# A change to a kernel

A Trainium2 kernel in raw Bass. Each change is traced through the code before it is run; then its result is given, and at the end why.

## The inputs

From the reference program:

~~~python
kernel_name = 'mk_audio_tower_d1_tok_aud1d768_r4_21a514'
~~~

The reference program's inputs, by name, type and shape:

~~~text
x: float32 [64, 4000]
L0_tok_conv_w0: float32 [128, 1, 10]
L0_tok_ln_g0: float32 [128]
L0_tok_ln_b0: float32 [128]
L0_tok_conv_w1: float32 [128, 128, 3]
L0_tok_ln_g1: float32 [128]
L0_tok_ln_b1: float32 [128]
L0_tok_conv_w2: float32 [128, 128, 3]
L0_tok_ln_g2: float32 [128]
L0_tok_ln_b2: float32 [128]
L0_tok_conv_w3: float32 [128, 128, 3]
L0_tok_ln_g3: float32 [128]
L0_tok_ln_b3: float32 [128]
L0_tok_conv_w4: float32 [128, 128, 3]
L0_tok_ln_g4: float32 [128]
L0_tok_ln_b4: float32 [128]
L0_tok_conv_w5: float32 [128, 128, 2]
L0_tok_ln_g5: float32 [128]
L0_tok_ln_b5: float32 [128]
L0_tok_conv_w6: float32 [128, 128, 2]
L0_tok_ln_g6: float32 [128]
L0_tok_ln_b6: float32 [128]
L0_tok_fln_g: float32 [128]
L0_tok_fln_b: float32 [128]
L0_tok_proj_w: float32 [128, 192]
L0_tok_proj_b: float32 [192]
L0_attn_w_qkv: float32 [576, 192]
L0_attn_w_proj: float32 [192, 192]
L0_attn_b_proj: float32 [192]
L0_ffn_router_w: float32 [192, 8]
L0_ffn_w_gate: float32 [8, 192, 192]
L0_ffn_w_up: float32 [8, 192, 192]
L0_ffn_w_down: float32 [8, 192, 192]
L0_ffn_ws_gate: float32 [192, 768]
L0_ffn_ws_up: float32 [192, 768]
L0_ffn_ws_down: float32 [768, 192]
L0_ffn_sg_w: float32 [192, 1]
L0_ffn_sg_b: float32 [1]
~~~

## The kernel

This version passes the check below. Parts that the changes do not touch are left out, as marked.

~~~python
from contextlib import ExitStack
from math import sqrt
import numpy as np
import concourse.bass as bass
from concourse import mybir
ALU = mybir.AluOpType
ACT = mybir.ActivationFunctionType
F32 = mybir.dt.float32
BF16 = mybir.dt.bfloat16
I32 = mybir.dt.int32
U32 = mybir.dt.uint32
AX = mybir.AxisListType
P = 128
BATCH, SAMPLES = 64, 4000
CH = 128
K0, STRIDE0 = 10, 5
CENTRE_EPS = 1e-5
RSQRT_GUESS = float(0x5F3759DF)
GROUP = 8
ROUND = 2 * GROUP
ROUNDS = BATCH // ROUND
POS0, ROW0 = 800, 802
SLICES = 8
SL = POS0 // SLICES
XROW = SAMPLES + STRIDE0
PARTS = 3
class Layer:
    def __init__(self, n, taps, pos, row, per_chunk, chunks, slot_chunks):
        self.n, self.taps, self.pos, self.row = n, taps, pos, row
        self.per_chunk = per_chunk
        self.chunks = chunks
        self.cols = per_chunk * pos
        self.w = self.cols // 4
        self.first_tap = slot_chunks
L1 = Layer(1, 3, 400, 402, 1, 8, 0)
L2 = Layer(2, 3, 200, 202, 2, 4, 3)
L3 = Layer(3, 3, 100, 102, 4, 2, 6)
L4 = Layer(4, 3, 50, 50, 8, 4, 9)
L5 = Layer(5, 2, 24, 24, 16, 2, 12)
L6 = Layer(6, 2, 12, 12, 16, 2, 14)
LAYERS = {x.n: x for x in (L1, L2, L3, L4, L5, L6)}
TAPS = 16
TOK = BATCH * L6.pos
TT = TOK // P
SEQ = L6.pos
D, HEADS, DH = 192, 12, 16
KD = D // 96
LANDMARKS = 64
PADS = LANDMARKS - SEQ
PINV_ITERS = 6
EXPERTS, HID, SHID = 8, 192, 768
class Steps:
    def __init__(self, eng, sem):
        self.eng, self.sem, self.base, self.n = eng, sem, 0, 0
    def done(self, ins):
        ins.then_inc(self.sem, 1)
        self.n += 1
    def settle(self):
        self.eng.wait_ge(self.sem, self.base + self.n)
    def at(self, base):
        self.base, self.n = base, 0
def newton_rsqrt(nc, steps, v, y, t, u):
    steps.done(nc.vector.tensor_scalar(y.bitcast(I32), v.bitcast(I32), -0.5, RSQRT_GUESS, ALU.mult, ALU.add))
    for _ in range(3):
        steps.settle()
        steps.done(nc.vector.tensor_tensor(t, v, y, ALU.mult))
        steps.settle()
        steps.done(nc.vector.scalar_tensor_tensor(out=u, in0=t, scalar=-0.5, in1=y, op0=ALU.mult, op1=ALU.mult))
        steps.settle()
        steps.done(nc.vector.scalar_tensor_tensor(out=y, in0=u, scalar=1.5, in1=y, op0=ALU.add, op1=ALU.mult))
    steps.settle()
def round_plan(last):
    order = []
    def conv(l, s, p, *between):
        order.append(("half", l, s, p))
        for step in between:
            step()
        order.append(("conv", l, s, p))
    def step(what, l, s, p=0):
        return lambda: order.append((what, l, s, p))
    var = lambda l, s, p: step("var", l, s, p)
    norm = lambda l, s: step("norm", l, s)
    rows = lambda l, s: step("rows", l, s)
    def scale(l, s, *chunks):
        def add():
            for c in chunks:
                order.append(("scale", l, s, c))
                if c % 2:
                    order.append(("gelu", l, s, c // 2))
        return add
    def first(s, a, b):
        for p in range(a, b):
            if not last:
                order.append(("first", 0, s, p))
    def prep(a, b):
        for k in range(a, b):
            if not last:
                order.append(("prep", 0, 0, k))
    conv(1, 0, 0)
    prep(0, 2)
    conv(1, 0, 1, var(1, 0, 0))
    prep(2, 5)
    conv(1, 0, 2, var(1, 0, 1))
    prep(5, 11)
    conv(1, 0, 3, var(1, 0, 2))
    prep(11, 12)
    conv(1, 1, 0, var(1, 0, 3), norm(1, 0))
    prep(12, 13)
    conv(1, 1, 1, var(1, 1, 0), rows(1, 0), scale(1, 0, 0, 1))
    scale(1, 0, 2, 3)()
    prep(13, 14)
    conv(1, 1, 2, var(1, 1, 1), scale(1, 0, 4, 5))
    scale(1, 0, 6, 7)()
    conv(1, 1, 3, var(1, 1, 2))
    conv(2, 0, 0, var(1, 1, 3), norm(1, 1))
    conv(2, 0, 1, var(2, 0, 0), rows(1, 1), scale(1, 1, 0, 1))
    scale(1, 1, 2, 3)()
    conv(2, 1, 0, scale(1, 1, 4, 5), var(2, 0, 1), norm(2, 0))
    scale(1, 1, 6, 7)()
    conv(2, 1, 1, rows(2, 0), scale(2, 0, 0, 1), var(2, 1, 0))
    scale(2, 0, 2, 3)()
    conv(3, 0, 0, var(2, 1, 1), norm(2, 1))
    first(0, 0, 4)
    rows(2, 1)()
    scale(2, 1, 0, 1)()
    var(3, 0, 0)()
    norm(3, 0)()
    scale(2, 1, 2, 3)()
    first(0, 4, 6)
    conv(3, 1, 0, rows(3, 0), scale(3, 0, 0, 1))
    first(0, 6, 8)
    if not last:
        var(3, 1, 0)()
        norm(3, 1)()
        first(1, 0, 8)
        rows(3, 1)()
        scale(3, 1, 0, 1)()
        return counted(order)
    conv(4, 0, 0, var(3, 1, 0), norm(3, 1))
    conv(4, 0, 1, var(4, 0, 0), rows(3, 1), scale(3, 1, 0, 1))
    conv(4, 1, 0, var(4, 0, 1), norm(4, 0))
    conv(4, 1, 1, rows(4, 0), scale(4, 0, 0, 1), var(4, 1, 0))
    scale(4, 0, 2, 3)()
    conv(5, 0, 0, var(4, 1, 1), norm(4, 1))
    rows(4, 1)()
    scale(4, 1, 0, 1)()
    var(5, 0, 0)()
    norm(5, 0)()
    scale(4, 1, 2, 3)()
    conv(5, 1, 0, rows(5, 0), scale(5, 0, 0, 1))
    conv(6, 0, 0, var(5, 1, 0), norm(5, 1))
    rows(5, 1)()
    scale(5, 1, 0, 1)()
    var(6, 0, 0)()
    norm(6, 0)()
    conv(6, 1, 0, rows(6, 0), scale(6, 0, 0, 1))
    var(6, 1, 0)()
    norm(6, 1)()
    rows(6, 1)()
    scale(6, 1, 0, 1)()
    return counted(order)
def counted(order):
    n = dict.fromkeys(("pair", "half", "conv", "var", "norm", "rows", "scale", "gelu", "first", "prep"), 0)
    out = []
    for what, l, s, p in order:
        out.append((what, l, s, p, dict(n)))
        n[what] += 1
        n["pair"] += what in ("conv", "first")
    return out, n
class Origin:
    def __init__(self, rounds, per):
        self.pair = ROUND + per["pair"] * rounds
        self.conv, self.sets = per["conv"] * rounds, per["norm"] * rounds
        self.scale, self.gelu = per["scale"] * rounds, per["gelu"] * rounds
def number_of(plan, what, layer, slot, p, kind):
    return next(n[kind] for a, b, c, d, n in plan if (a, b, c, d) == (what, layer, slot, p))
def gelus_before(plan, layer, slot):
    return {p: n["gelu"] for what, l, s, p, n in plan if (what, l, s) == ("gelu", layer, slot)}
def conv_tower(nc, io, res, top):
    body, per = round_plan(False)
    last, _ = round_plan(True)
    PRE = ROUND
    sem = lambda n: top.enter_context(nc.semaphore(n))
    x_in = sem("x_in")
    w_in = sem("w_in")
    s_const = sem("s_const")
    s_w0 = sem("s_w0")
    w0_in = sem("w0_in")
    weights_ready = sem("weights_ready")
    parts_ready = sem("parts_ready")
    parts_out = sem("parts_out")
    win_in = sem("win_in")
    y_ready = sem("y_ready")
    y_copied = sem("y_copied")
    y_taken = sem("y_taken")
    var_read = sem("var_read")
    var_done = sem("var_done")
    rstd_ready = sem("rstd_ready")
    rstd_turned = sem("rstd_turned")
    rows_ready = sem("rows_ready")
    bc_ready = sem("bc_ready")
    scaled = sem("scaled")
    gelu_done = sem("gelu_done")
    steps_sem = sem("steps_sem")
    ident, h6, lnp = res["ident"], res["h6"], res["lnp"]
    with ExitStack() as ctx:
        sb = lambda n, s, d=F32: ctx.enter_context(nc.sbuf_tensor(n, s, d))
        ps = ctx.enter_context(nc.psum_tensor("ps", [P, 8, 512], F32))
        ypair = [ps[:, 0:2, :], ps[:, 2:4, :]]
        spread = [ps[:, 4, :], ps[:, 5, :]]
        var_ps = ps[:, 6, :]
        rows_ps = ps[:, 7, :].bitcast(BF16)
        h0 = sb("h0", [P, 2, GROUP, ROW0])
        h1 = sb("h1", [P, 2, GROUP, L1.row])
        h2 = sb("h2", [P, 2, GROUP, L2.row])
        h3 = sb("h3", [P, ROUNDS, 2, GROUP, L3.row])
        h4 = sb("h4", [P, BATCH, L4.row])
        h5 = sb("h5", [P, BATCH, L5.row])
        sq = sb("sq", [P, 2, 2, 400])
        win = sb("win", [PARTS * PARTS * K0, ROUND * POS0], BF16)
        w = sb("w", [P, TAPS, CH])
        wmean = sb("wmean", [P, TAPS])
        w0 = sb("w0", [P, K0])
        w0_parts = sb("w0_parts", [K0, PARTS, CH], BF16)
        w0_rest = sb("w0_rest", [K0, CH])
        w0_stack = sb("w0_stack", [PARTS * PARTS * K0, CH], BF16)
        w0_pairs = sb("w0_pairs", [P, K0, K0])
        gram = sb("gram", [P, K0, K0])
        averager = sb("averager", [P, P])
        pick = sb("pick", [96, 8, P], BF16)
        ident16 = sb("ident16", [P, P], BF16)
        xs = sb("xs", [P, STRIDE0 * (SL + 1)])
        u = sb("u", [P, K0, SL])
        scaled_win = sb("scaled_win", [P, K0, SL])
        parts = sb("parts", [P, PARTS, K0, SL], BF16)
        v0, r0, t0, t1 = (sb(n, [P, SL]) for n in ("v0", "r0", "t0", "t1"))
        vs, rs, ts, us, rest = (sb(n, [100, 2, 32]) for n in ("vs", "rs", "ts", "us", "rest"))
        rparts = sb("rparts", [100, 2, 4, 96], BF16)
        rows = sb("rows", [96, 2, 400], BF16)
        windows_dram = nc.dram_tensor("windows_dram", [ROUNDS, PARTS * K0, ROUND * POS0], BF16, kind="Internal").ap()
        xwin = xs[:, :].rearrange("p (t k) -> p k t", k=STRIDE0)
        tap = lambda k: xwin[:, k % STRIDE0, k // STRIDE0:k // STRIDE0 + SL]
        def chunk(l, slot, c, r):
            L = LAYERS[l]
            a, n = c * L.per_chunk, L.per_chunk
            if l >= 4:
                a += slot * BATCH // 2
            if l <= 2:
                return (h1, h2)[l - 1][:, slot, a:a + n, 0:L.pos]
            if l == 3:
                return h3[:, bass.ds(r, 1), slot, a:a + n, 0:L.pos].rearrange("p o b t -> p (o b) t")
            if l == 4:
                return h4[:, a:a + n, 0:L.pos]
            if l == 5:
                return h5[:, a:a + n, 0:L.pos]
            return h6[:, :].rearrange("p (b t) -> p b t", t=L.pos)[:, a:a + n, :]
        def source(l, slot, c, t):
            L = LAYERS[l]
            a, n = c * L.per_chunk, L.per_chunk
            if l >= 4:
                a += slot * BATCH // 2
            cut = slice(t, t + 2 * L.pos - 1, 2)
            if l <= 3:
                return (h0, h1, h2)[l - 1][:, slot, a:a + n, cut]
            if l == 4:
                return h3[:, :, :, :, :].rearrange("p r s b t -> p (r s b) t")[:, a:a + n, cut]
            return (h4, h5)[l - 5][:, a:a + n, cut]
        def for_rounds(eng, run):
            run(body, 0, Origin(0, per))
            with eng.Fori(1, ROUNDS - 1) as r:
                run(body, r, Origin(r, per))
            run(last, ROUNDS - 1, Origin(ROUNDS - 1, per))
        def joined(l, s, p, r):
            L = LAYERS[l]
            a, n = 2 * p * L.per_chunk, 2 * L.per_chunk
            if l >= 4:
                a += s * BATCH // 2
            if l <= 2:
                return (h1, h2)[l - 1][:, s, a:a + n, 0:L.pos]
            if l == 3:
                return h3[:, bass.ds(r, 1), s, a:a + n, 0:L.pos].rearrange("p o b t -> p (o b) t")
            if l == 4:
                return h4[:, a:a + n, 0:L.pos]
            if l == 5:
                return h5[:, a:a + n, 0:L.pos]
            return h6[:, :].rearrange("p (b t) -> p b t", t=L.pos)[:, a:a + n, :]
        with nc.Block() as block:
            @block.sync
            def _(sp):
                def samples(r):
                    b0 = ROUND * r
                    src = io["x"][bass.ds(b0, ROUND), :]
                    lanes = bass.AP(src.tensor, src.offset, [[XROW, ROUND], [STRIDE0 * SL, SLICES], [1, STRIDE0 * (SL + 1)]])
                    sp.dma_start(xs[:, :], lanes).then_inc(x_in, 16)
                def windows(r, more):
                    sp.wait_ge(parts_ready, r + 1)
                    if more:
                        samples(r + 1)
                    scratch = windows_dram[bass.ds(r, 1), :, :].rearrange("o k c -> (o k) c")
                    sp.dma_start(scratch.rearrange("k (l t) -> l k t", t=SL),
                                 parts[:, :, :, :].rearrange("p a k t -> p (a k) t")).then_inc(parts_out, 16)
                    sp.wait_ge(parts_out, 16 * (r + 1))
                    return scratch
                def back(scratch):
                    for a in range(PARTS):
                        sp.dma_start(win[a * PARTS * K0:(a + 1) * PARTS * K0, :], scratch).then_inc(win_in, 16)
                samples(0)
                sp.dma_start(w0[:, :], io["w0"]).then_inc(w_in, 16)
                sp.dma_start(lnp[:, :], io["lnp"]).then_inc(w_in, 16)
                sp.dma_start(w[:, :, :], io["w"]).then_inc(w_in, 16)
                sp.wait_ge(s_w0, 5)
                for a in range(PARTS):
                    for b in range(PARTS):
                        row = (a * PARTS + b) * K0
                        sp.dma_start(w0_stack[row:row + K0, :], w0_parts[:, a, :]).then_inc(w0_in, 16)
                back(windows(0, True))
                def middle(r):
                    scratch = windows(r, True)
                    sp.wait_ge(y_ready, PRE + per["pair"] * (r - 1))
                    back(scratch)
                with sp.Fori(1, ROUNDS - 1) as r:
                    middle(r)
                scratch = windows(ROUNDS - 1, False)
                sp.wait_ge(y_ready, PRE + per["pair"] * (ROUNDS - 2))
                back(scratch)
            @block.gpsimd
            def _(pool):
                pool.memset(averager[:, :], 1.0 / CH).then_inc(s_const, 1)
                pool.memset(ident[:, :], 0.0).then_inc(s_const, 1)
                pool.memset(ident16[:, :], 0.0).then_inc(s_const, 1)
                pool.memset(pick[:, :, :], 0.0).then_inc(s_const, 1)
                pool.memset(rparts[:, :, :, :], 0.0).then_inc(s_const, 1)
                pool.memset(h0[:, :, :, POS0:ROW0], 0.0).then_inc(s_const, 1)
                pool.memset(h1[:, :, :, L1.pos:L1.row], 0.0).then_inc(s_const, 1)
                pool.memset(h2[:, :, :, L2.pos:L2.row], 0.0).then_inc(s_const, 1)
                pool.memset(h3[:, :, :, :, L3.pos:L3.row], 0.0).then_inc(s_const, 1)
                pool.wait_ge(s_const, 4)
                for m in (ident, ident16):
                    pool.affine_select(out=m[:, :], in_=m[:, :], compare_op=ALU.not_equal, fill=1.0, base=0,
                                       pattern=[[-1, P]], channel_multiplier=1).then_inc(s_const, 1)
                for a in range(PARTS):
                    if a:
                        pool.wait_ge(s_const, 11 + a)
                    pool.affine_select(out=pick[:, :, :], in_=pick[:, :, :], compare_op=ALU.not_equal, fill=1.0,
                                       base=-32 * a, pattern=[[-1, 8], [0, P]], channel_multiplier=1).then_inc(s_const, 1)
            CONSTS = 14
            @block.tensor
            def _(pe):
                pe.wait_ge(s_const, CONSTS)
                pe.wait_ge(w_in, 48)
                pe.matmul(spread[0][:, 0:K0], averager[:, :], w0[:, :], start=True, stop=True).then_inc(s_w0, 1)
                pe.wait_ge(s_w0, 3)
                pe.matmul(spread[1][:, 0:K0 * K0], averager[:, :], w0_pairs[:, :, :], start=True, stop=True).then_inc(s_w0, 1)
                pe.transpose(ps[0:K0, 6, 0:CH], w0[:, :], ident[:, :]).then_inc(weights_ready, 1)
                def first(b, bank):
                    for h in range(2):
                        mm = pe.matmul(ypair[bank][:, h, 0:400], w0_stack[:, :],
                                       win[:, b * POS0 + h * 400:b * POS0 + h * 400 + 400], start=True, stop=True)
                    mm.then_inc(y_ready, 1)
                pe.wait_ge(w0_in, 16 * PARTS * PARTS)
                pe.wait_ge(win_in, 48)
                for b in range(PRE):
                    if b >= 2:
                        pe.wait_ge(y_taken, b - 1)
                    first(b, b % 2)
                pe.wait_ge(weights_ready, 2)
                def run(plan, r, o):
                    pairs = ["first", "first"] + [x[0] for x in plan if x[0] in ("conv", "first")]
                    for what, l, s, p, n in plan:
                        L, pair, bank = LAYERS.get(l), n["pair"], n["pair"] % 2
                        if what in ("half", "first"):
                            if pairs[pair] == "first":
                                pe.wait_ge(y_taken, o.pair + pair - 1)
                            else:
                                pe.wait_ge(y_copied, o.conv + n["conv"] - (pairs[pair + 1] == "conv"))
                        if what == "first":
                            if n["first"] == 0:
                                pe.wait_ge(win_in, 48 * (r + 2))
                            first(s * GROUP + p, bank)
                        elif what in ("half", "conv"):
                            c = int(what == "conv")
                            if l == 1:
                                batch = 2 * p + c
                                at = (GROUP * s + batch if isinstance(r, int) and r == 0 else
                                      o.pair - per["pair"] + number_of(body, "first", 0, s, batch, "pair"))
                                pe.wait_ge(y_taken, at + 1)
                            elif l == 4:
                                behind = 0 if (s, p) < (1, 1) else gelus_before(plan, 3, 1)[0] + 1
                                pe.wait_ge(gelu_done, o.gelu + behind)
                            else:
                                done = gelus_before(plan, l - 1, s)
                                pe.wait_ge(gelu_done, o.gelu + done[min(2 * p + c, max(done))] + 1)
                            out = ypair[bank][:, c, 0:L.cols].rearrange("p (b t) -> p b t", t=L.pos)
                            for t in range(L.taps):
                                mm = pe.matmul(out, w[:, L.first_tap + t, :], source(l, s, 2 * p + c, t),
                                               start=(t == 0), stop=(t == L.taps - 1))
                            if c:
                                mm.then_inc(y_ready, 1)
                        elif what == "var":
                            pe.wait_ge(y_taken, o.pair + number_of(plan, "conv", l, s, p, "pair") + 1)
                            before = o.sets + n["norm"]
                            if p == 0 and not (isinstance(before, int) and before < 1):
                                pe.wait_ge(var_read, before)
                            for c in range(2):
                                for q in range(4):
                                    at = q * L.chunks + 2 * p + c
                                    mm = pe.matmul(var_ps[0:L.w, at:at + 1],
                                                   sq[:, n["var"] % 2, c, q * L.w:(q + 1) * L.w], averager[:, 0:1],
                                                   start=True, stop=True)
                            mm.then_inc(var_done, 1)
                        elif what == "rows":
                            pe.wait_ge(rstd_ready, o.sets + n["rows"] + 1)
                            for q in range(4):
                                mm = pe.transpose(rows_ps[0:96, q * L.w:(q + 1) * L.w],
                                                  rparts[0:L.w, s, q, :], ident16[0:L.w, 0:L.w])
                            mm.then_inc(rstd_turned, 1)
                        elif what == "scale":
                            if p == 0:
                                pe.wait_ge(rows_ready, o.sets + n["rows"])
                            used = o.scale + n["scale"] - 1
                            if not (isinstance(used, int) and used < 1):
                                pe.wait_ge(scaled, used)
                            pe.matmul(spread[n["scale"] % 2][:, 0:L.cols], pick[:, p, :],
                                      rows[:, s, 0:L.cols], start=True, stop=True).then_inc(bc_ready, 1)
                for_rounds(pe, run)
            @block.scalar
            def _(act):
                act.wait_ge(w_in, 48)
                def first(s, p, b, pair):
                    act.wait_ge(y_ready, pair + 1)
                    act.activation(h0[:, s, p, 0:POS0].rearrange("p (h t) -> p h t", h=2), ypair[b][:, :, 0:400],
                                   ACT.Gelu, scale=lnp[:, 0:1], bias=lnp[:, 1:2]).then_inc(y_taken, 1)
                for p in range(PRE):
                    first(p // GROUP, p % GROUP, p % 2, p)
                def run(plan, r, o):
                    for what, l, s, p, n in plan:
                        L, bank = LAYERS.get(l), n["pair"] % 2
                        if what == "first":
                            first(s, p, bank, o.pair + n["pair"])
                        elif what == "conv":
                            act.wait_ge(y_copied, o.conv + n["conv"] + 1)
                            used = o.conv + n["conv"] - 1
                            if not (isinstance(used, int) and used < 1):
                                act.wait_ge(var_done, used)
                            if l == 3:
                                act.nop(nofuse=True)
                            act.activation(sq[:, n["conv"] % 2, :, 0:L.cols].rearrange("p c (b t) -> p c b t", t=L.pos),
                                           joined(l, s, p, r).rearrange("p (c b) t -> p c b t", c=2), ACT.Square).then_inc(y_taken, 1)
                        elif what == "gelu":
                            act.wait_ge(scaled, o.scale + n["scale"])
                            if l == 3:
                                act.nop(nofuse=True)
                            both = joined(l, s, p, r)
                            act.activation(both, both, ACT.Gelu, scale=lnp[:, 2 * l:2 * l + 1],
                                           bias=lnp[:, 2 * l + 1:2 * l + 2]).then_inc(gelu_done, 1)
                for_rounds(act, run)
            @block.vector
            def _(dve):
                steps = Steps(dve, steps_sem)
                dve.wait_ge(s_w0, 1)
                nc.vector.tensor_tensor(w0[:, :], w0[:, :], spread[0][:, 0:K0], ALU.subtract).then_inc(s_w0, 1)
                dve.wait_ge(s_w0, 2)
                nc.vector.tensor_tensor(w0_pairs[:, :, :], w0[:, :].unsqueeze(2).broadcast_to([P, K0, K0]),
                                        w0[:, :].unsqueeze(1).broadcast_to([P, K0, K0]), ALU.mult).then_inc(s_w0, 1)
                dve.wait_ge(s_w0, 4)
                steps.done(nc.vector.tensor_scalar(gram[:, :, :], spread[1][:, 0:K0 * K0].rearrange("p (a b) -> p a b", a=K0), 2.0, None, ALU.mult))
                dve.wait_ge(weights_ready, 1)
                turned = ps[0:K0, 6, 0:CH]
                steps.done(nc.vector.tensor_copy(w0_parts[:, 0, :], turned))
                steps.settle()
                steps.done(nc.vector.tensor_tensor(w0_rest[:, :], turned, w0_parts[:, 0, :], ALU.subtract))
                steps.settle()
                steps.done(nc.vector.tensor_copy(w0_parts[:, 1, :], w0_rest[:, :]))
                steps.settle()
                nc.vector.tensor_tensor(w0_parts[:, 2, :], w0_rest[:, :], w0_parts[:, 1, :], ALU.subtract).then_inc(s_w0, 1)
                def prepare(r, part):
                    if part == 0:
                        dve.wait_ge(x_in, 16 * (r + 1))
                    if part < K0:
                        steps.settle()
                        for k in range(K0 - part):
                            l = k + part
                            if part == 0:
                                steps.done(nc.vector.tensor_scalar(u[:, k, :], tap(l), gram[:, k, l:l + 1], 0.5, ALU.mult, ALU.mult))
                            else:
                                steps.done(nc.vector.scalar_tensor_tensor(out=u[:, k, :], in0=tap(l), scalar=gram[:, k, l:l + 1],
                                                                          in1=u[:, k, :], op0=ALU.mult, op1=ALU.add))
                    elif part == K0:
                        steps.settle()
                        for h in range(2):
# ... lines 491 to 496 left out
                        steps.settle()
                    elif part == K0 + 1:
                        newton_rsqrt(nc, steps, v0[:, :], r0[:, :], t0[:, :], t1[:, :])
                    elif part == K0 + 2:
                        for h in range(2):
                            steps.done(nc.vector.tensor_tensor(scaled_win[:, 5 * h:5 * h + 5, :], xwin[:, :, h:h + SL],
                                                               r0[:, :].unsqueeze(1).broadcast_to([P, 5, SL]), ALU.mult))
                        steps.settle()
                        if not (isinstance(r, int) and r == 0):
                            dve.wait_ge(parts_out, 16 * r)
                        steps.done(nc.vector.tensor_copy(parts[:, 0, :, :], scaled_win[:, :, :]))
                        steps.settle()
                    else:
                        steps.done(nc.vector.tensor_tensor(scaled_win[:, :, :], scaled_win[:, :, :], parts[:, 0, :, :], ALU.subtract))
                        steps.settle()
# ... lines 512 to 515 left out
                PREP = K0 + 4
# ... lines 517 to 526 left out
                dve.wait_ge(s_const, CONSTS)
                def run(plan, r, o):
                    for what, l, s, p, n in plan:
                        L, bank = LAYERS.get(l), n["pair"] % 2
                        if what == "conv":
                            dve.wait_ge(y_ready, o.pair + n["pair"] + 1)
                            nc.vector.tensor_copy(
                                joined(l, s, p, r).rearrange("p (c b) t -> p c b t", c=2),
                                ypair[bank][:, :, 0:L.cols].rearrange("p c (b t) -> p c b t", t=L.pos)).then_inc(y_copied, 1)
                        elif what == "prep":
                            prepare(r + 1, p)
                        elif what == "norm":
                            k, sl, wide = 4 * L.chunks, s, L.w
                            v, y, t, q, left = (x[0:wide, sl, 0:k] for x in (vs, rs, ts, us, rest))
                            part = lambda a: rparts[0:wide, sl, :, 32 * a:32 * a + L.chunks]
                            four = lambda x: x.rearrange("p (q c) -> p q c", q=4)
                            dve.wait_ge(var_done, o.conv + n["var"])
                            nc.vector.tensor_scalar(v, var_ps[0:wide, 0:k], CENTRE_EPS, None, ALU.add).then_inc(var_read, 1)
                            dve.wait_ge(var_read, o.sets + n["norm"] + 1)
# ... lines 546 to 552 left out
                            nc.vector.tensor_tensor(part(2), four(left), part(1), ALU.subtract).then_inc(rstd_ready, 1)
                        elif what == "rows":
                            dve.wait_ge(rstd_turned, o.sets + n["rows"] + 1)
                            nc.vector.tensor_copy(rows[:, s, 0:L.cols],
                                                  rows_ps[0:96, 0:L.cols]).then_inc(rows_ready, 1)
                        elif what == "scale":
                            dve.wait_ge(bc_ready, o.scale + n["scale"] + 1)
                            if p % 2 == 0:
                                dve.wait_ge(y_copied, o.conv + number_of(plan, "conv", l, s, p // 2, "conv") + 1)
                            h = chunk(l, s, p, r)
                            nc.vector.tensor_tensor(h, h, spread[n["scale"] % 2][:, 0:L.cols].rearrange(
                                "p (b t) -> p b t", t=L.pos), ALU.mult).then_inc(scaled, 1)
                start = steps.n
                run(body, 0, Origin(0, per))
                each = steps.n - start
                with dve.Fori(1, ROUNDS - 1) as r:
                    steps.at(start + each * r)
                    run(body, r, Origin(r, per))
                    assert steps.n == each
                steps.at(start + each * (ROUNDS - 1))
                run(last, ROUNDS - 1, Origin(ROUNDS - 1, per))
class Rows(Steps):
    def mark(self):
        return self.base + self.n
    def until(self, mark):
        self.eng.wait_ge(self.sem, mark)
# ... lines 579 to 593 left out
def turn(pe, ps, src, ident, done):
    for k in range(KD):
        for t in range(TT):
            mm = pe.transpose(ps[0:96, k, t * P:(t + 1) * P], src[:, t, 96 * k:96 * k + 96], ident[:, :])
    mm.then_inc(done, 1)
def attention(nc, io, res, top):
    sem = lambda n: top.enter_context(nc.semaphore(n))
# ... lines 601 to 618 left out
    R = SEQ + 1
    HL = HEADS // 2
    ROOT = sqrt(PADS)
    ident, h6, lnp, hidden = (res[k] for k in ("ident", "h6", "lnp", "hidden"))
    with ExitStack() as ctx:
        sb = lambda n, s, d=F32: ctx.enter_context(nc.sbuf_tensor(n, s, d))
        pt = ctx.enter_context(nc.psum_tensor("pt", [P, 4, 1024], F32))
# ... lines 626 to 648 left out
        qkv_dram = nc.dram_tensor("qkv_dram", [TOK, 3 * D], F32, kind="Internal").ap()
        attn_dram = nc.dram_tensor("attn_dram", [TOK, D], F32, kind="Internal").ap()
        q_l, k_l, v_l = (lanes[:, :, a, :] for a in range(3))
        LOADS = 5
        ROWS_EACH = 2 * (R - 1)
        with nc.Block() as block:
            @block.sync
            def _(sp):
                sp.dma_start(proj_w[:, :], io["proj_w"]).then_inc(a_in, 16)
                sp.dma_start(proj_b[:, :], io["proj_b"].partition_broadcast(P)).then_inc(a_in, 16)
                sp.dma_start(qkv_w[:, :, :], io["qkv_w"].rearrange("(k p) n -> p k n", k=KD)).then_inc(a_in, 16)
                sp.dma_start(out_w[:, :, :], io["out_w"].rearrange("(k p) n -> p k n", k=KD)).then_inc(a_in, 16)
                sp.dma_start(out_b[:, :], io["out_b"].partition_broadcast(P)).then_inc(a_in, 16)
                for t in range(TT):
                    sp.wait_ge(qkv_copied, t + 1)
                    sp.dma_start(qkv_dram[t * P:(t + 1) * P, :], qkv[:, t, :]).then_inc(qkv_out, 16)
                sp.wait_ge(qkv_out, 16 * TT)
                for half in range(2):
                    src = qkv_dram.rearrange("(b i) (a g c) -> b i a g c", i=SEQ, a=3, g=2)[:, :, :, half, :]
                    sp.dma_start(lanes[half * BATCH:(half + 1) * BATCH, :, :, :], src).then_inc(lanes_in, 16)
                sp.wait_ge(out_lanes, 1)
                for half in range(2):
                    dst = attn_dram.rearrange("(b i) (g c) -> b i g c", i=SEQ, g=2)[:, :, half, :]
                    sp.dma_start(dst, attn[half * BATCH:(half + 1) * BATCH, :, :]).then_inc(o_out, 16)
                sp.wait_ge(o_out, 32)
                sp.dma_start(attn_tok[:, :, :], attn_dram.rearrange("(t p) c -> p t c", p=P)).then_inc(o_in, 16)
            @block.tensor
            def _(pe):
                for t in range(TT):
                    mm = pe.transpose(pt[:, 0, t * P:(t + 1) * P], h6[:, t * P:(t + 1) * P], ident[:, :])
                mm.then_inc(turned, 1)
                pe.wait_ge(to_pe, 1)
                for t in range(TT):
                    mm = pe.transpose(pt[:, 1, t * P:(t + 1) * P], norm6[:, t, :], ident[:, :])
                mm.then_inc(turned, 1)
                pe.wait_ge(to_pe, 2)
                pe.wait_ge(a_in, 16 * LOADS)
                for t in range(TT):
                    mm = pe.matmul(pt[:, 2 + t // 4, (t % 4 // 2) * 512 + (t % 2) * D:(t % 4 // 2) * 512 + (t % 2) * D + D],
                                   norm6t[:, t * P:(t + 1) * P], proj_w[:, :], start=True, stop=True)
                mm.then_inc(projected, 1)
                pe.wait_ge(to_pe, 3)
                turn(pe, pt, xhat, ident, turned)
                pe.wait_ge(to_pe, 4)
                for t in range(TT):
                    if t >= 2:
                        pe.wait_ge(qkv_copied, t - 1)
                    for n in range(2):
                        for k in range(KD):
                            mm = pe.matmul(pt[:, 2 + t % 2, n * 512:n * 512 + 288], xhat_t[:, k, t * P:(t + 1) * P],
                                           qkv_w[:, k, n * 288:(n + 1) * 288], start=(k == 0), stop=(k == KD - 1))
                    mm.then_inc(qkv_ready, 1)
                pe.wait_ge(o_in, 16)
                turn(pe, pt, attn_tok, ident, turned)
                pe.wait_ge(to_pe, 5)
                for t in range(TT):
                    for k in range(KD):
                        mm = pe.matmul(pt[:, 2 + t // 4, (t % 4 // 2) * 512 + (t % 2) * D:(t % 4 // 2) * 512 + (t % 2) * D + D],
                                       xhat_t[:, k, t * P:(t + 1) * P], out_w[:, k, :], start=(k == 0), stop=(k == KD - 1))
                mm.then_inc(projected, 1)
            @block.gpsimd
            def _(pool):
                pool.memset(eye[:, :, :], 0.0).then_inc(eye_ready, 1)
                pool.wait_ge(eye_ready, 1)
                pool.affine_select(out=eye[:, :, :], in_=eye[:, :, :], compare_op=ALU.not_equal, fill=1.0, base=0,
                                   pattern=[[1, R], [-1, R]], channel_multiplier=0).then_inc(eye_ready, 1)
                pool.memset(smat[:, :, 0, :], ROOT / LANDMARKS).then_inc(eye_ready, 1)
                pool.wait_ge(eye_ready, 3)
                pool.memset(smat[:, :, 0, 0], PADS / LANDMARKS).then_inc(eye_ready, 1)
                pool.wait_ge(peaks, 2)
                pool.partition_all_reduce(all_norms[:, :], norms[:, :], P, bass.bass_isa.ReduceOp.max).then_inc(peaks, 1)
            @block.scalar
            def _(act):
                for t in range(TT):
                    act.wait_ge(qkv_ready, t + 1)
                    act.copy(qkv[:, t, :].rearrange("p (n c) -> p n c", n=2),
                             pt[:, 2 + t % 2, :].rearrange("p (n c) -> p n c", n=2)[:, :, 0:288]).then_inc(qkv_copied, 1)
                act.wait_ge(scores_ready, 1)
                act.activation(scores[:, :, :, :], scores[:, :, :, :], ACT.Exp, scale=DH ** -0.5).then_inc(exp_done, 1)
                act.activation(epad[:, :, :], peak[:, :, :], ACT.Exp, scale=-(DH ** -0.5)).then_inc(exp_done, 1)
                def mirror(m, before):
                    for i in range(R - 1):
                        act.wait_ge(row_done, before + i + 1)
                        act.copy(m[:, :, i + 1:R, i], m[:, :, i, i + 1:R]).then_inc(mirrored, 1)
                mirror(e2, 0)
                with act.Fori(0, PINV_ITERS) as n:
                    mirror(e2, (R - 1) + ROWS_EACH * n)
                    mirror(e1, 2 * (R - 1) + ROWS_EACH * n)
            @block.vector
            def _(dve):
# ... lines 739 to 749 left out
                def projected_tiles():
                    for c in range(TT // 2):
                        bank = pt[:, 2 + c // 2, (c % 2) * 512:(c % 2) * 512 + 2 * D]
                        yield hidden[:, 2 * c:2 * c + 2, :], bank.rearrange("p (t n) -> p t n", t=2)
# ... lines 754 to 760 left out
                steps.done(nc.vector.tensor_tensor(hidden[:, :, :], hidden[:, :, :], out_b[:, :].unsqueeze(1)
                                                   .broadcast_to([P, TT, D]), ALU.add))
                def rows(n, first, second, out):
                    marks = []
                    for i in range(n + 1):
                        if i < n:
                            a, b = first(i), second(i)
                            size = 1
                            for x in a.shape[1:]:
                                size *= x
                            at = rowt[:, i % 2, 0:size].rearrange("p (a b c) -> p a b c", a=a.shape[1], b=a.shape[2])
                            if i >= 2:
                                steps.until(marks[i - 2][1])
                            steps.done(nc.vector.tensor_tensor(at, a, b, ALU.mult))
                            marks.append([steps.mark(), None, at])
                        if i >= 1:
                            m = marks[i - 1]
                            steps.until(m[0])
                            steps.done(nc.vector.tensor_reduce(out(i - 1), m[2], AX.X, ALU.add))
                            m[1] = steps.mark()
                    steps.settle()
# ... lines 782 to 826 left out
                def product(a, b, out, before):
                    lines = lambda i: [P, HL, R - i, R]
                    marks = []
                    for i in range(R + 1):
                        if i < R:
                            at = rowt[:, i % 2, 0:HL * (R - i) * R].rearrange("p (a b c) -> p a b c", a=HL, b=R - i)
                            if i >= 2:
                                dve.wait_ge(row_done, before + i - 1)
                            steps.done(nc.vector.tensor_tensor(at, a[:, :, i, :].unsqueeze(2).broadcast_to(lines(i)),
                                                               b[:, :, i:R, :], ALU.mult))
                            marks.append((steps.mark(), at))
                        if i >= 1:
                            steps.until(marks[i - 1][0])
                            ins = nc.vector.tensor_reduce(out[:, :, i - 1, i - 1:R], marks[i - 1][1], AX.X, ALU.add)
                            if i - 1 < R - 1:
                                ins.then_inc(row_done, 1)
                            else:
                                steps.done(ins)
                    steps.settle()
# ... lines 846 to 862 left out
                STEPS_EACH = 2 * (R + 1) + 2
                with dve.Fori(0, PINV_ITERS) as n:
                    steps.at(start + STEPS_EACH * n)
                    product(e1, e1, e2, (R - 1) + ROWS_EACH * n)
                    steps.done(nc.vector.scalar_tensor_tensor(out=lined(c4), in0=lined(e1), scalar=3.0, in1=lined(e2),
# ... lines 868 to 872 left out
                    assert steps.n == STEPS_EACH
                steps.at(start + STEPS_EACH * PINV_ITERS)
                deep = [P, HL, DH, R]
                w_t = wv[:, :, :, :].rearrange("p h k d -> p h d k")
# ... lines 877 to 887 left out
def experts(nc, io, res, top):
    sem = lambda n: top.enter_context(nc.semaphore(n))
# ... lines 890 to 903 left out
    N_HID = EXPERTS * HID + SHID
    MT = N_HID // P
    ROUTED_T = EXPERTS * HID // P
    ident, hidden = res["ident"], res["hidden"]
    gate_w, up_w, down_w, router_w, gate_b = (res[k] for k in ("gate_w", "up_w", "down_w", "router_w", "gate_b"))
    def parts_of(unit):
        if unit == 0:
            return [(ROUTED_T + i, 0, P) for i in range(SHID // P)]
        a, b = (unit - 1) * HID, unit * HID
        out = []
        while a < b:
            end = min(b, (a // P + 1) * P)
            out.append((a // P, a % P, a % P + end - a))
            a = end
        return out
    with ExitStack() as ctx:
        sb = lambda n, s, d=F32: ctx.enter_context(nc.sbuf_tensor(n, s, d))
        pf = ctx.enter_context(nc.psum_tensor("pf", [P, 4, 1024], F32))
# ... lines 922 to 925 left out
        NE = EXPERTS + 1
# ... lines 927 to 938 left out
            def _(sp):
                for t in range(TT):
                    sp.wait_ge(summed, TT * EXPERTS + t + 1)
                    sp.dma_start(io["out"][t * P:(t + 1) * P, :], hidden[:, t, :]).then_inc(out_done, 16)
                sp.wait_ge(out_done, 16 * TT)
            @block.gpsimd
            def _(pool):
                pool.iota(iota_i[:, :], pattern=[[1, 8]], base=0, channel_multiplier=0).then_inc(iota_ready, 1)
            @block.tensor
            def _(pe):
                pe.wait_ge(f_pe, 1)
                turn(pe, pf, xhat, ident, f_turned)
                pe.wait_ge(f_pe, 2)
                pe.wait_ge(res["f_in"], 16 * res["f_loads"])
                for t in range(TT):
                    for k in range(KD):
                        mm = pe.matmul(pf[:, 2, t * NE:(t + 1) * NE], xhat_t[:, k, t * P:(t + 1) * P], router_w[:, k, :],
                                       start=(k == 0), stop=(k == KD - 1))
                mm.then_inc(routed, 1)
                pe.wait_ge(logits_ready, 1)
                for m in range(MT):
                    if m >= 2:
                        pe.wait_ge(act_ready, m - 1)
                    for g, w in ((0, gate_w), (1, up_w)):
                        for n in range(2):
                            for k in range(KD):
                                mm = pe.matmul(pf[:, 2 * (m % 2) + g, n * 512:n * 512 + TOK // 2], w[:, k, m * P:(m + 1) * P],
                                               xhat_t[:, k, n * TOK // 2:(n + 1) * TOK // 2],
                                               start=(k == 0), stop=(k == KD - 1))
                    mm.then_inc(up_ready, 1)
                for unit in range(NE):
                    for t in range(TT):
                        n = unit * TT + t
                        if unit == 0:
                            pe.wait_ge(act_ready, MT)
                        if n >= 8:
                            pe.wait_ge(summed, n - 7)
                        rows = parts_of(unit)
                        for j, (tile, a, b) in enumerate(rows):
                            mm = pe.matmul(pf[:, n % 8 // 2, (n % 2) * 512:(n % 2) * 512 + D], acts[a:b, tile, t * P:(t + 1) * P],
                                           down_w[a:b, tile, :], start=(j == 0), stop=(j == len(rows) - 1))
                        mm.then_inc(down_ready, 1)
            @block.scalar
            def _(act):
                act.wait_ge(logits_ready, 1)
                act.activation(prob[:, :, :], logit[:, :, :], ACT.Exp).then_inc(f_exp, 1)
                for m in range(MT):
                    act.wait_ge(up_ready, m + 1)
                    if m >= 2:
                        act.wait_ge(act_ready, m - 1)
                    act.activation(silu[:, m % 2, :].rearrange("p (n c) -> p n c", n=2),
                                   pf[:, 2 * (m % 2), :].rearrange("p (n c) -> p n c", n=2)[:, :, 0:TOK // 2],
                                   ACT.Silu).then_inc(silu_done, 1)
# ... lines 992 to 1056 left out
def shared_tensors(nc, ctx):
    sb = lambda n, s, d=F32: ctx.enter_context(nc.sbuf_tensor(n, s, d))
    return {"ident": sb("ident", [P, P]), "h6": sb("h6", [P, TOK]), "lnp": sb("lnp", [P, 16]),
            "hidden": sb("hidden", [P, TT, D])}
def expert_weights(nc, io, res, ctx):
    sb = lambda n, s, d=F32: ctx.enter_context(nc.sbuf_tensor(n, s, d))
    N = EXPERTS * HID + SHID
    res.update(gate_w=sb("gate_w", [96, KD, N]), up_w=sb("up_w", [96, KD, N]), down_w=sb("down_w", [P, N // P, D]),
               router_w=sb("router_w", [96, KD, EXPERTS + 1]), gate_b=sb("gate_b", [P, 1]),
               f_in=ctx.enter_context(nc.semaphore("experts_in")), f_loads=5)
    with nc.Block() as block:
        @block.sync
        def _(sp):
            halves = lambda x: x.rearrange("(k p) n -> p k n", k=KD)
            sp.dma_start(res["router_w"][:, :, :], halves(io["router_w"])).then_inc(res["f_in"], 16)
            sp.dma_start(res["gate_b"][:, :], io["gate_b"].partition_broadcast(P)).then_inc(res["f_in"], 16)
            sp.dma_start(res["gate_w"][:, :, :], halves(io["gate_w"])).then_inc(res["f_in"], 16)
            sp.dma_start(res["up_w"][:, :, :], halves(io["up_w"])).then_inc(res["f_in"], 16)
            sp.dma_start(res["down_w"][:, :, :], io["down_w"].rearrange("(t p) n -> p t n", p=P)).then_inc(res["f_in"], 16)
def audio_tower(nc, io):
    with ExitStack() as top:
        res = shared_tensors(nc, top)
        conv_tower(nc, io, res, top)
        expert_weights(nc, io, res, top)
        attention(nc, io, res, top)
        experts(nc, io, res, top)
def kernel(**a):
# ... lines 1084 to 1086 left out
    conv = [g[f"L0_tok_conv_w{i}"] for i in range(7)]
    names = [(f"L0_tok_ln_g{i}", f"L0_tok_ln_b{i}") for i in range(7)] + [("L0_tok_fln_g", "L0_tok_fln_b")]
    by_hidden = lambda x: x.transpose(1, 0, 2).reshape(D, EXPERTS * HID)
    arrays = {
        "x": np.pad(g["x"], ((0, 0), (0, STRIDE0))),
        "w0": conv[0][:, 0, :],
        "w": np.concatenate([c.transpose(1, 2, 0) for c in conv[1:]], 1),
        "lnp": np.stack([g[n] for pair in names for n in pair], 1),
        "proj_w": g["L0_tok_proj_w"],
        "proj_b": g["L0_tok_proj_b"],
# ... lines 1097 to 1104 left out
    }
    nc = bacc.Bacc("TRN2", target_bir_lowering=False, num_devices=1)
    io, sent = {}, {}
    for name, x in arrays.items():
        x = np.ascontiguousarray(x)
        sent[f"in_{name}"] = x
        io[name] = nc.dram_tensor(f"in_{name}", x.shape, mybir.dt.from_np(x.dtype), kind="ExternalInput").ap()
    io["out"] = nc.dram_tensor("out_tokens", (TOK, D), F32, kind="ExternalOutput").ap()
# ... lines 1113 to 1116 left out
~~~

## The check

Each version is built for the chip and then run in the instruction-level simulator with its race detector on. The run must end, and the outputs must be finite and agree with the reference within bounds. A version can fail by a data race, a semaphore race, a deadlock, NaN or inf, wrong values, a read of memory that it has not written, or a refusal by the build. The simulator fills memory that was never written with NaN and refuses most reads of bytes that still belong to an earlier tile.

## Change 1, to the kernel above

~~~diff
--- before.py
+++ after.py
@@ -90,7 +90,7 @@
         return add
     def first(s, a, b):
         for p in range(a, b):
-            if not last:
+            if s or not last:
                 order.append(("first", 0, s, p))
     def prep(a, b):
         for k in range(a, b):
@@ -98,12 +98,19 @@
                 order.append(("prep", 0, 0, k))
     conv(1, 0, 0)
     prep(0, 2)
-    conv(1, 0, 1, var(1, 0, 0))
+    first(1, 0, 2)
+    conv(1, 0, 1)
     prep(2, 5)
-    conv(1, 0, 2, var(1, 0, 1))
+    var(1, 0, 0)()
+    first(1, 2, 4)
+    conv(1, 0, 2)
     prep(5, 11)
-    conv(1, 0, 3, var(1, 0, 2))
+    var(1, 0, 1)()
+    first(1, 4, 6)
+    conv(1, 0, 3)
     prep(11, 12)
+    var(1, 0, 2)()
+    first(1, 6, 8)
     conv(1, 1, 0, var(1, 0, 3), norm(1, 0))
     prep(12, 13)
     conv(1, 1, 1, var(1, 1, 0), rows(1, 0), scale(1, 0, 0, 1))
@@ -120,19 +127,19 @@
     conv(2, 1, 1, rows(2, 0), scale(2, 0, 0, 1), var(2, 1, 0))
     scale(2, 0, 2, 3)()
     conv(3, 0, 0, var(2, 1, 1), norm(2, 1))
-    first(0, 0, 4)
+    first(0, 0, 2)
     rows(2, 1)()
     scale(2, 1, 0, 1)()
     var(3, 0, 0)()
     norm(3, 0)()
     scale(2, 1, 2, 3)()
-    first(0, 4, 6)
+    first(0, 2, 4)
     conv(3, 1, 0, rows(3, 0), scale(3, 0, 0, 1))
-    first(0, 6, 8)
     if not last:
+        first(0, 4, 6)
         var(3, 1, 0)()
         norm(3, 1)()
-        first(1, 0, 8)
+        first(0, 6, 8)
         rows(3, 1)()
         scale(3, 1, 0, 1)()
         return counted(order)
@@ -169,7 +176,7 @@
     return out, n
 class Origin:
     def __init__(self, rounds, per):
-        self.pair = ROUND + per["pair"] * rounds
+        self.pair = GROUP + per["pair"] * rounds
         self.conv, self.sets = per["conv"] * rounds, per["norm"] * rounds
         self.scale, self.gelu = per["scale"] * rounds, per["gelu"] * rounds
 def number_of(plan, what, layer, slot, p, kind):
@@ -179,7 +186,7 @@
 def conv_tower(nc, io, res, top):
     body, per = round_plan(False)
     last, _ = round_plan(True)
-    PRE = ROUND
+    PRE = GROUP
     sem = lambda n: top.enter_context(nc.semaphore(n))
     x_in = sem("x_in")
     w_in = sem("w_in")
@@ -189,7 +196,7 @@
     weights_ready = sem("weights_ready")
     parts_ready = sem("parts_ready")
     parts_out = sem("parts_out")
-    win_in = sem("win_in")
+    win_in = [sem("win_in0"), sem("win_in1")]
     y_ready = sem("y_ready")
     y_copied = sem("y_copied")
     y_taken = sem("y_taken")
@@ -301,9 +308,10 @@
                                  parts[:, :, :, :].rearrange("p a k t -> p (a k) t")).then_inc(parts_out, 16)
                     sp.wait_ge(parts_out, 16 * (r + 1))
                     return scratch
-                def back(scratch):
+                def back(scratch, slot):
+                    cut = slice(slot * GROUP * POS0, (slot + 1) * GROUP * POS0)
                     for a in range(PARTS):
-                        sp.dma_start(win[a * PARTS * K0:(a + 1) * PARTS * K0, :], scratch).then_inc(win_in, 16)
+                        sp.dma_start(win[a * PARTS * K0:(a + 1) * PARTS * K0, cut], scratch[:, cut]).then_inc(win_in[slot], 16)
                 samples(0)
                 sp.dma_start(w0[:, :], io["w0"]).then_inc(w_in, 16)
                 sp.dma_start(lnp[:, :], io["lnp"]).then_inc(w_in, 16)
@@ -313,16 +321,18 @@
                     for b in range(PARTS):
                         row = (a * PARTS + b) * K0
                         sp.dma_start(w0_stack[row:row + K0, :], w0_parts[:, a, :]).then_inc(w0_in, 16)
-                back(windows(0, True))
-                def middle(r):
-                    scratch = windows(r, True)
-                    sp.wait_ge(y_ready, PRE + per["pair"] * (r - 1))
-                    back(scratch)
+                scratch = windows(0, True)
+                back(scratch, 0)
+                back(scratch, 1)
+                read = number_of(body, "first", 0, 1, GROUP - 1, "pair") + 1
+                def middle(r, more):
+                    scratch = windows(r, more)
+                    sp.wait_ge(y_ready, PRE + per["pair"] * (r - 1) + read)
+                    back(scratch, 0)
+                    back(scratch, 1)
                 with sp.Fori(1, ROUNDS - 1) as r:
-                    middle(r)
-                scratch = windows(ROUNDS - 1, False)
-                sp.wait_ge(y_ready, PRE + per["pair"] * (ROUNDS - 2))
-                back(scratch)
+                    middle(r, True)
+                middle(ROUNDS - 1, False)
             @block.gpsimd
             def _(pool):
                 pool.memset(averager[:, :], 1.0 / CH).then_inc(s_const, 1)
@@ -344,6 +354,7 @@
                     pool.affine_select(out=pick[:, :, :], in_=pick[:, :, :], compare_op=ALU.not_equal, fill=1.0,
                                        base=-32 * a, pattern=[[-1, 8], [0, P]], channel_multiplier=1).then_inc(s_const, 1)
             CONSTS = 14
+            HALF_IN = 16 * PARTS
             @block.tensor
             def _(pe):
                 pe.wait_ge(s_const, CONSTS)
@@ -358,7 +369,7 @@
                                        win[:, b * POS0 + h * 400:b * POS0 + h * 400 + 400], start=True, stop=True)
                     mm.then_inc(y_ready, 1)
                 pe.wait_ge(w0_in, 16 * PARTS * PARTS)
-                pe.wait_ge(win_in, 48)
+                pe.wait_ge(win_in[0], HALF_IN)
                 for b in range(PRE):
                     if b >= 2:
                         pe.wait_ge(y_taken, b - 1)
@@ -374,15 +385,19 @@
                             else:
                                 pe.wait_ge(y_copied, o.conv + n["conv"] - (pairs[pair + 1] == "conv"))
                         if what == "first":
-                            if n["first"] == 0:
-                                pe.wait_ge(win_in, 48 * (r + 2))
+                            if p == 0:
+                                pe.wait_ge(win_in[s], HALF_IN * (r + 2 - s))
                             first(s * GROUP + p, bank)
                         elif what in ("half", "conv"):
                             c = int(what == "conv")
                             if l == 1:
                                 batch = 2 * p + c
-                                at = (GROUP * s + batch if isinstance(r, int) and r == 0 else
-                                      o.pair - per["pair"] + number_of(body, "first", 0, s, batch, "pair"))
+                                if s == 1:
+                                    at = o.pair + number_of(plan, "first", 0, 1, batch, "pair")
+                                elif isinstance(r, int) and r == 0:
+                                    at = batch
+                                else:
+                                    at = o.pair - per["pair"] + number_of(body, "first", 0, 0, batch, "pair")
                                 pe.wait_ge(y_taken, at + 1)
                             elif l == 4:
                                 behind = 0 if (s, p) < (1, 1) else gelus_before(plan, 3, 1)[0] + 1
~~~

### Trace

**Step 1. The diff by hunk.**
- `round_plan`: `first` is kept in the last plan for s=1. The s=1 firsts move among `conv(1,0,*)`, the `var(1,0,*)` steps move behind the next conv, and the s=0 firsts are re-split 2/2/2/2. Touched: ypair banks, h0, `y_ready`, `y_taken`, sq, var_ps.
- `Origin.pair` and `PRE` go from ROUND (16) to GROUP (8).
- `win_in` becomes two semaphores.
- `back(scratch, slot)` loads half of win, columns slot*6400 to +6400.
- `middle` waits for a different `y_ready` value and also serves the last round.
- PE: per-half `win_in` waits, and a new `at` for layer 1.

**Step 2. Pair numbering.** Body plan:

| Pairs | Item |
|---|---|
| 0 | conv(1,0,0) |
| 1, 2 | firsts s1 p0, p1 |
| 3 | conv(1,0,1) |
| 4, 5 | firsts s1 p2, p3 |
| 6 | conv(1,0,2) |
| 7, 8 | firsts s1 p4, p5 |
| 9 | conv(1,0,3) |
| 10, 11 | firsts s1 p6, p7 |
| 12–15 | conv(1,1,*) |
| 16–19 | layer 2 |
| 20 | conv(3,0,0) |
| 21–24 | firsts s0 p0–3 |
| 25 | conv(3,1,0) |
| 26–29 | firsts s0 p4–7 |

There are 14 convs and 16 firsts, so 30 pairs. PRE=8 and 30 are both even, so `n["pair"] % 2` keeps alternating across rounds. PRE ends with two firsts and so does the body, so the seed `["first", "first"]` still describes the two preceding pairs.

**Step 3. Can a ypair bank be rewritten before its reader is done?** `pairs[pair]` names the kind of pair-2.
- Pair 1: first, `y_taken >= o.pair`, so the earlier section is taken.
- Pair 2: pair 0 is a conv and pair 1 a first. The wait is `y_copied >= o.conv + 1`, which is exactly pair 0.
- Pair 3: `y_taken >= o.pair + 2`, which is pair 1.
- Pair 5: conv pair 3 is number 1, and the wait is o.conv+2.
- Pair 12: first pair 10, o.pair+11. Pair 13: first pair 11, o.pair+12.
- Pair 14: convs at 12 and 13, so o.conv+6-1=5, and pair 12 is conv number 4.
- Pair 21: 13-1=12, conv pair 19. Pair 22: 13, conv pair 20. Pair 27: 14, conv pair 25.
- Last plan, pair 21 = conv(3,1,0): 13-1=12, pair 19.

ACT alone raises `y_taken`, in plan order, and DVE alone raises `y_copied`. The Trainium skill's PSUM page requires software to separate engines by bank and quadrant; these counts do so.

**Step 4. h0.** Reads of slot 1: `at = o.pair + number_of(plan, "first", 0, 1, batch, "pair")`. Batch 0 gives o.pair+1, waited as o.pair+2; batch 7 gives o.pair+11, waited as o.pair+12. These are this round's firsts, and the last plan still has them through `if s or not last`.

Slot 0 in round 0: `at = batch`, PRE firsts 0 to 7. In round r: o.pair-30+21 for batch 0 and o.pair-30+29 for batch 7. These match the previous body, and round 3's predecessor is also a body.

Could ACT overwrite slot 1 while the previous round's conv(1,1,*) reads it? `act.wait_ge(y_ready, pair + 1)` comes from a matmul issued after those convs. The skill's TensorE page says matmuls complete in program order, so that count proves the reads are over. Slot 0 is rewritten from pair 21 on, after its readers at pairs 0, 3, 6 and 9. Closed.

**Step 5. win and its two semaphores.** `first(s * GROUP + p, bank)` reads columns (8s+p)*800, so slot s covers [6400s, 6400s+6400), the same cut that `back` writes. The scratch uses the same column order.

Waits: `HALF_IN * (r + 2 - s)`. For s=1, rounds 0 to 3 wait 48, 96, 144, 192. For s=0, PRE waits 48 and rounds 0 to 2 wait 96, 144, 192. `back` runs four times per slot, 48 each, so every value is reached exactly.

Can a later load fill an earlier count? `read` = 11+1 = 12. `middle(1)` waits `y_ready >= 8+0+12 = 20`, `middle(2)` 50, `middle(3)` 80. At 20, PE has passed both `win_in[0] >= 48` and `win_in[1] >= 48` and finished first(1,7) of round 0. At 50 it has passed `win_in[0] >= 96` (round 0) and `win_in[1] >= 96` (round 1). So only one set of three loads per semaphore is outstanding when a wait is open, and each wait needs all 48, as the DMA page demands full counts.

Slot 0 overwritten by `middle(r)` was last read by pairs 21–29 of round r-2, or by PRE; both lie below the `y_ready` value. Slot 1 was last read at pair 11 of round r-1, exactly the value waited for.

**Step 6. Does the SP wait make a cycle?** `middle(r)` needs `parts_ready >= r+1`, from preps in round r-1 that end after conv(1,1,1), pair 13. It then needs pair 11 of round r-1. PE first needs the result at pair 21 of round r-1. Neither input depends on that load: first(1,0) of round r-1 waits for 48*r, from `middle(r-1)`.

`windows(r, more)` issues `samples(r + 1)` before the `y_ready` wait, so `x_in` for the next prepare is not held back. The final `middle(ROUNDS - 1, False)` issues no sample load, as before. The last statements of prepare are left out, but the diff leaves prep order and count alone. No cycle.

**Step 7. The moved vars and sq.** Var order equals conv order, so `n["var"] % 2` picks the sq half that the same conv wrote; 14 convs keep parity. ACT's conv 2 waits `var_done >= 1`; PE issues var(1,0,0) before first p2 and conv(1,0,2). Conv 3 waits 2, and var(1,0,1) precedes it; conv 4 waits 3, and var(1,0,2) precedes it.

In a later round conv 0 waits o.conv-1 and conv 1 waits o.conv, both issued in the previous round. var(1,0,1) waits `y_taken >= o.pair + 4`, its own Square at pair 3. var(1,0,0) still waits on `var_read` for the earlier norm, and norm(1,0) waits four vars. Closed on both data and progress.

**Step 8. End of the body.** ACT order: conv 20, firsts 21–22, gelus (2,1,*), firsts 23–24, gelu (3,0), conv 25, firsts 26–29, gelu (3,1). PE waits at pair 25 for o.pair+24 (first 23), behind the gelus (2,1,*), whose scales PE issued earlier. gelu (3,0) is fed by scales between half and conv of pair 25; PE reaches them without needing conv 25's Square. var(3,1,0) waits o.pair+26, conv 25, after PE issued firsts 26 and 27; first 27 needs only `y_copied` 14 from DVE. First 28 waits o.pair+27. No mutual wait appears.

**Step 9. Legality.** `scratch[:, cut]` is a plain 30-row HBM slice with contiguous 12,800-byte rows; its SBUF side takes partitions from dim 0. One semaphore is added. The loop expressions are sums and products of r with constants, as in the old waits. `HALF_IN` is defined before PE uses it.

**Step 10. Weighing.** No fault was found. The riskiest access is the reload of win slot 1 during the round that has just consumed it; `sp.wait_ge(y_ready, PRE + per["pair"] * (r - 1) + read)` closes it, with 20, 50 and 80 landing exactly on first(1,7). The forecast is that the version passes; the remaining doubt lies in the left-out lines and the length of the dependency chains.

Verdict before the run: it passes the check (chance of passing: 90 in 100).

### Result

The version passed the check.

## Why change 1 passed

A near version failed with a semaphore race:

~~~text
SemaphoreRace: PE (I-165) waits for semaphore $108 win_in >= 48, which can be met by SP (I-70) (incremented it to 16), SP (I-71) (incremented it to 32), SP (I-72) (incremented it to 48) and also by SP (I-73) (incremented it to 64), SP (I-74) (incremented it to 80), SP (I-75) (incremented it to 96): on hardware the wait may pass after either.
~~~

From that version to this one:

~~~diff
--- before.py
+++ after.py
@@ -197,5 +197,5 @@
     parts_ready = sem("parts_ready")
     parts_out = sem("parts_out")
-    win_in = sem("win_in")
+    win_in = [sem("win_in0"), sem("win_in1")]
     y_ready = sem("y_ready")
     y_copied = sem("y_copied")
@@ -309,8 +309,8 @@
                     sp.wait_ge(parts_out, 16 * (r + 1))
                     return scratch
-                def back(scratch, half):
-                    cut = slice(half * GROUP * POS0, (half + 1) * GROUP * POS0)
+                def back(scratch, slot):
+                    cut = slice(slot * GROUP * POS0, (slot + 1) * GROUP * POS0)
                     for a in range(PARTS):
-                        sp.dma_start(win[a * PARTS * K0:(a + 1) * PARTS * K0, cut], scratch[:, cut]).then_inc(win_in, 16)
+                        sp.dma_start(win[a * PARTS * K0:(a + 1) * PARTS * K0, cut], scratch[:, cut]).then_inc(win_in[slot], 16)
                 samples(0)
                 sp.dma_start(w0[:, :], io["w0"]).then_inc(w_in, 16)
@@ -370,5 +370,5 @@
                     mm.then_inc(y_ready, 1)
                 pe.wait_ge(w0_in, 16 * PARTS * PARTS)
-                pe.wait_ge(win_in, HALF_IN)
+                pe.wait_ge(win_in[0], HALF_IN)
                 for b in range(PRE):
                     if b >= 2:
@@ -387,5 +387,5 @@
                         if what == "first":
                             if p == 0:
-                                pe.wait_ge(win_in, HALF_IN * (2 * r + (2 if s else 3)))
+                                pe.wait_ge(win_in[s], HALF_IN * (r + 2 - s))
                             first(s * GROUP + p, bank)
                         elif what in ("half", "conv"):
~~~

The most fragile place is the pair of loads issued back to back, `back(scratch, 0)` then `back(scratch, 1)`, with no wait between them. PE's first wait needs slot 0 only.

In the near version both calls raised one `win_in`. Its message lists I-70 to I-72 (16, 32, 48) and I-73 to I-75 (64, 80, 96) as able to meet `win_in >= 48`. These are evidently the three loads of each half, so PE could begin `first(0, 0)` on columns not yet landed. The Trainium skill's DMA page states the same rule: DMAs in flight on one semaphore can fill each other's count.

Here `.then_inc(win_in[slot], 16)` splits the counts. PE waits `win_in[0]` for 48, 96, 144, 192 and `win_in[1]` for 48, 96, 144, 192, and four calls per slot supply exactly those.

The next set for a slot waits for `y_ready` 20, 50 or 80, that is, first(1,7) of rounds 0, 1 and 2. By then PE has passed the earlier waits on both semaphores and has read both old halves, so `win` may be rewritten. In the kernel before the change one `win_in` was enough: each whole load after the first came behind a `y_ready` wait.

On a chip. No chip run of this version is shown, and a pass in the simulator leaves that open.

The trace in hindsight. Step 5 decided it: the counts per slot and the 20, 50, 80 gate close both the semaphore and the overwrite of `win`, and step 6 shows that the gate makes no cycle.

Step 1 is false in a detail: "the `var(1,0,*)` steps move behind the next conv". Only parts 0, 1 and 2 move; `conv(1, 1, 0, var(1, 0, 3), norm(1, 0))` is unchanged. Step 7 uses the right order, so nothing rests on it.

Step 6 leaned on the left-out end of `prepare`, where `parts_ready` is raised, and said so. The pass settles that doubt for the simulator, along with the long dependency chains named in step 10.

To carry over. When one DMA load is split into parts that are issued without a wait between them and consumed at different times, check that no wait for one part can be met by another part's increments in place of its own, and that the next load of that part is issued after the wait has passed or after the loads that the wait counts have completed.
